# Early dense blocks, ten merge buffers on one semaphore each, backlog-first tile lists, and the last weight prefetch moved to the ACT queue

A Trainium2 kernel in raw Bass, reviewed for correctness before it was run.

## The reference

~~~python
import numpy as np
import jax
import jax.numpy as jnp
def _softmax(x, axis=-1):
    return jax.nn.softmax(x, axis=axis)
def _gelu(x):
    return jax.nn.gelu(x, approximate=True)
def _silu(x):
    return jax.nn.silu(x)
def _sigmoid(x):
    return jax.nn.sigmoid(x)
def _layernorm(x, axis=-1, eps=1e-05):
    m = jnp.mean(x, axis=axis, keepdims=True)
    v = jnp.var(x, axis=axis, keepdims=True)
    return (x - m) / jnp.sqrt(v + eps)
def _scatter_add(tgt, idx, src, axis=0):
    return tgt.at[idx].add(src)
def _segment_sum(src, seg, n):
    return jax.ops.segment_sum(src, seg, n)
kernel_name = 'mk_gnn_ffn_d1_gnn_r8_a15924'
def setup_inputs(seed: int=0):
    np.random.seed(seed)
    _w = jnp.asarray
    def _rec_inputs():
        import jax
        import jax.numpy as jnp
        _gk = jax.random.key(seed)
        x = -0.0003713 + 1 * jax.random.normal(jax.random.fold_in(_gk, 1), (6250, 256), jnp.float32)
        src = jax.random.randint(jax.random.fold_in(_gk, 2), (100000,), 0, 6250, jnp.int32)
        dst = jnp.minimum((6250 * jax.random.uniform(jax.random.fold_in(_gk, 3), (100000,)) ** 2.0).astype(jnp.int32), 49999)
        _o = jnp.argsort(dst, stable=True)
        src = src[_o]
        dst = dst[_o]
        return (x, src, dst)
    x, src, dst = _rec_inputs()
    def _L0_gnn_setup():
        import jax, jax.numpy as jnp
        import numpy as np
        N_NODES = 6250
        N_EDGES = 100000
        D_IN = 256
        D_OUT = 256
        key = jax.random.key(seed)
        k_feat, k_src, k_dst, k_ws, k_wn, k_b = jax.random.split(key, 6)
        feat = jax.random.normal(k_feat, (N_NODES, D_IN), dtype=jnp.float32)
        src = jax.random.randint(k_src, (N_EDGES,), 0, N_NODES)
        dst = jax.random.randint(k_dst, (N_EDGES,), 0, N_NODES)
        scale = 1.0 / np.sqrt(D_IN)
        W_self = jax.random.normal(k_ws, (D_IN, D_OUT), dtype=jnp.float32) * scale
        W_neigh = jax.random.normal(k_wn, (D_IN, D_OUT), dtype=jnp.float32) * scale
        b = jnp.zeros((D_OUT,), dtype=jnp.float32)
        return {'feat': feat, 'W_self': W_self, 'W_neigh': W_neigh, 'b': b, 'src': src, 'dst': dst}
    _L0_gnn_all = _L0_gnn_setup()
    _L0_gnn_in = {k: v for k, v in _L0_gnn_all.items() if k in ('W_self', 'W_neigh', 'b')}
    del _L0_gnn_all
    def _L0_ffn_setup():
        import jax, jax.numpy as jnp
        import numpy as np
        E = 8
        K = 2
        D = 256
        H = 512
        DOUT = 256
        EPS = 1e-05
        key = jax.random.key(seed)
        ks = jax.random.split(key, 9)
        s = 0.02
        return {'x': jax.random.normal(ks[0], (4, 1024, D), jnp.float32), 'gamma': 1.0 + 0.05 * jax.random.normal(ks[1], (D,), jnp.float32), 'beta': 0.05 * jax.random.normal(ks[2], (D,), jnp.float32), 'Wr': 0.01 * jax.random.normal(ks[3], (D, E), jnp.float32), 'br': jnp.zeros((E,), jnp.float32), 'W1': s * jax.random.normal(ks[4], (E, D, H), jnp.float32), 'b1': s * jax.random.normal(ks[5], (E, H), jnp.float32), 'W2': s * jax.random.normal(ks[6], (E, H, DOUT), jnp.float32), 'b2': s * jax.random.normal(ks[7], (E, DOUT), jnp.float32)}
    _L0_ffn_all = _L0_ffn_setup()
    _L0_ffn_in = {k: v for k, v in _L0_ffn_all.items() if k in ('gamma', 'beta', 'Wr', 'br', 'W1', 'b1', 'W2', 'b2')}
    del _L0_ffn_all
    return {'x': x, 'src': src, 'dst': dst, 'L0_gnn_W_self': _L0_gnn_in['W_self'], 'L0_gnn_W_neigh': _L0_gnn_in['W_neigh'], 'L0_gnn_b': _L0_gnn_in['b'], 'L0_ffn_gamma': _L0_ffn_in['gamma'], 'L0_ffn_beta': _L0_ffn_in['beta'], 'L0_ffn_Wr': _L0_ffn_in['Wr'], 'L0_ffn_br': _L0_ffn_in['br'], 'L0_ffn_W1': _L0_ffn_in['W1'], 'L0_ffn_b1': _L0_ffn_in['b1'], 'L0_ffn_W2': _L0_ffn_in['W2'], 'L0_ffn_b2': _L0_ffn_in['b2']}
def reference(x, src, dst, L0_gnn_W_self, L0_gnn_W_neigh, L0_gnn_b, L0_ffn_gamma, L0_ffn_beta, L0_ffn_Wr, L0_ffn_br, L0_ffn_W1, L0_ffn_b1, L0_ffn_W2, L0_ffn_b2):
    import jax
    import jax.numpy as jnp
    def _L0_gnn_ref(feat, W_self, W_neigh, b, src, dst):
        import jax, jax.numpy as jnp
        import numpy as np
        N_NODES = 6250
        N_EDGES = 100000
        D_IN = 256
        D_OUT = 256
        n = feat.shape[0]
        msg = feat[src]
        agg = jax.ops.segment_sum(msg, dst, num_segments=n)
        deg = jax.ops.segment_sum(jnp.ones_like(dst, dtype=feat.dtype), dst, num_segments=n)
        h_neigh = agg / jnp.maximum(deg, 1.0)[:, None]
        out = feat @ W_self + h_neigh @ W_neigh + b
        return out
    def _L0_ffn_ref(x, gamma, beta, Wr, br, W1, b1, W2, b2):
        import jax, jax.numpy as jnp
        import numpy as np
        E = 8
        K = 2
        D = 256
        H = 512
        DOUT = 256
        EPS = 1e-05
        mu = jnp.mean(x, axis=-1, keepdims=True)
        var = jnp.mean(jnp.square(x - mu), axis=-1, keepdims=True)
        xn = (x - mu) * jax.lax.rsqrt(var + EPS) * gamma + beta
        logits = jnp.einsum('bsd,de->bse', xn, Wr) + br
        top_vals, top_idx = jax.lax.top_k(logits, K)
        w = jax.nn.softmax(top_vals, axis=-1)
        w_full = jnp.einsum('bsk,bske->bse', w, jax.nn.one_hot(top_idx, E, dtype=w.dtype))
        y = jnp.zeros(x.shape[:-1] + (DOUT,), x.dtype)
        for e in range(E):
            h = jax.nn.gelu(jnp.einsum('bsd,dh->bsh', xn, W1[e]) + b1[e], approximate=False)
            y_e = jnp.einsum('bsh,hd->bsd', h, W2[e]) + b2[e]
            y = y + y_e * w_full[..., e, None]
        return y
    x = x + _L0_gnn_ref(_layernorm(x, axis=-1), L0_gnn_W_self, L0_gnn_W_neigh, L0_gnn_b, src, dst)
    x = x + _L0_ffn_ref(_layernorm(x, axis=-1)[None], L0_ffn_gamma, L0_ffn_beta, L0_ffn_Wr, L0_ffn_br, L0_ffn_W1, L0_ffn_b1, L0_ffn_W2, L0_ffn_b2)[0]
    return x
_drawn_inputs = setup_inputs
def setup_inputs(seed=0):
    import zlib
    import numpy as np
    out = dict(_drawn_inputs(seed))
    spreads = {'L0_gnn_b': (0.0, 0.1), 'L0_ffn_br': (0.0, 0.1)}
    factors = {'L0_ffn_gamma': 8.0, 'L0_ffn_beta': 6.89, 'L0_ffn_b1': 8.0, 'L0_ffn_b2': 6.081}
    for name, (base, spread) in spreads.items():
        noise = np.random.default_rng([zlib.crc32(name.encode()), seed]).standard_normal(out[name].shape)
        drawn = base * np.exp(spread * noise) if base else spread * noise
        out[name] = jnp.asarray(drawn.astype(out[name].dtype))
    for name, factor in factors.items():
        out[name] = (out[name] * factor).astype(out[name].dtype)
    return out
~~~

## The kernel before

This version passed the check below.

Parts that the change does not touch are left out, as marked.

~~~python
import math
from contextlib import ExitStack
import concourse.bass as bass
from concourse import mybir
P = 128
F32 = mybir.dt.float32
I32 = mybir.dt.int32
U32 = mybir.dt.uint32
ALU = mybir.AluOpType
ACT = mybir.ActivationFunctionType
AX = mybir.AxisListType
EPS = 1e-5
GT = 4
GS = 4
LC = 7
CHUNKS = (3, *[LC] * 6, 4)
AHEAD = 5
XF = 3
XP = 6
XR = 9
XW = 3
XY = 6
CONSTS = 20
EMPTY = 16
RAW = 4
DENSE_BLOCKS = ()
DENSE_GAP = (1.25, 2.4)
MERGE_CLAIMS = ((36, 12), (40, 16), (46, 20))
MERGE_BUFFERS = 5
FIRST_LIST = 4
LIST_STEP = 4
FINISH_GAP = 3.45
TILE_GAP = 1.75
BLOCK_STEPS = {"turn": (0, 0), "copy": (1, 0), "product": (2, 1), "x1": (3, 1), "root": (3, 1), "normal": (4, 2),
               "store": (4, 2), "second": (5, 2), "turn_normal": (5, 3), "copy_normal": (6, 3), "router": (7, 4),
               "choose": (8, 4), "shares": (8, 4), "place": (9, 5), "slots": (10, 5), "count": (11, 6), "list": (12, 6),
               "scatter": (13, 7)}
TILE_STEPS = {"turn": (0, 0), "copy": (1, 0), "hidden": (2, 1), "bias": (3, 1), "gelu": (3, 1), "result": (4, 2),
              "weigh": (5, 2), "add": (9, 5)}
DENSE_STEPS = {"hidden": 0, "bias": 1, "gelu": 1, "result": 2, "sum": 3}
# ... lines 41 to 104 left out
def build(nc, x, src, dst, w_self, w_neigh, b_gnn, gamma, beta, w_r, b_r, w1, b1, w2, b2, out):
    NP, D = x.shape
    NB = NP // P
    NT = src.shape[1]
    NG = NT // GT
    DK = D // P
    NE, _, H = w1.shape
    HK = H // P
    R = D + 2
    NJ_ALL = (2 * NP + NE * (P - 1)) // P
    CAP = NP + P
    first_of = [sum(CHUNKS[:c]) for c in range(len(CHUNKS) + 1)]
    LC_N = len(CHUNKS)
    assert first_of[-1] == NB and NG % GS == 0 and NJ_ALL <= P and DK == 2 and NE == 8
    done_at, block_at, dense_at, lists, tile_at, list_of, order, merges = plan(NB, NG, NE)
    NJ = len(list_of)
    EARLY = NE * len(DENSE_BLOCKS)
    UNITS = EARLY + NJ
    merge_buffer = [i % 2 if at is not None else i % MERGE_BUFFERS for i, (n, c, at) in enumerate(merges)]
    merge_use = [merge_buffer[:i].count(merge_buffer[i]) for i in range(len(merges))]
    STAGE_MERGES = len([at for n, c, at in merges if at is not None])
# ... lines 126 to 135 left out
    DENSE = max(block_at["router"][NB - 1], tile_at["hidden"][-1] + 1)
    END = max(tile_at["add"][-1] + 1, DENSE + NE + 1)
    table = nc.dram_tensor("feature_table", [NP, D], F32, kind="Internal").ap()
    node_rows = nc.dram_tensor("node_rows", [2 * NP + 3 * P, D], F32, kind="Internal").ap()
    rows_tab = nc.dram_tensor("expert_rows", [NE * CAP + EMPTY * P, R], F32, kind="Internal").ap()
# ... lines 141 to 143 left out
    with ExitStack() as ctx:
        def sb(name, shape, dt=F32):
            return ctx.enter_context(nc.sbuf_tensor(name, shape, dt))
        def sem(name):
            return ctx.enter_context(nc.semaphore(name))
        bank = [ctx.enter_context(nc.psum_tensor(f"bank{i}", [P, 512], F32)) for i in range(8)]
# ... lines 150 to 219 left out
        share = [sb(f"share{s}", [P, 1]) for s in range(2)]
        places = sb("places", [P, NE])
        chosen_place = sb("chosen_place", [P, 2, NE])
        slot_f = sb("slot_f", [P, 2])
        placed_so_far = sb("placed_so_far", [P, NE])
        cnt_i = sb("cnt_i", [1, NE], I32)
        full_i = sb("full_i", [1, NE], I32)
        fresh = sb("fresh", [1, NE])
        upto = sb("upto", [1, NE + 1])
        handed = sb("handed", [1, NE])
        tile_0 = sb("tile_0", [1, NE + 1])
        tile_d = sb("tile_d", [1, NE])
        reach = sb("reach", [1, NJ_ALL, NE])
        list_f = sb("list_f", [1, 2, NJ_ALL])
        list_i = sb("list_i", [1, NJ_ALL, 2], I32)
        end_i = sb("end_i", [1, NE], I32)
        spread = [sb(f"spread{c}", [P, NE]) for c in range(2)]
        two_shares = sb("two_shares", [P, 2])
        dense_t = dst_i[:, 0:DK * P].bitcast(F32).rearrange("p (k t) -> p k t", k=DK)
# ... lines 239 to 263 left out
        class Pass:
# ... lines 265 to 310 left out
            def nth(self, n):
                return rank[n] if self.planned else n
            def unit(self, j):
                return unit_of_tile[j] if self.planned else j
            def slot(self, n, depth):
                return n % depth if self.planned else 0
            def use(self, n, depth):
                return n // depth + 1 if self.planned else n + 1
            def freed(self, n, depth):
                return max(n - depth + 1, 0) if self.planned else n
        main, again = Pass("p", True), Pass("r", False)
        d_hidden, d_biased, d_gelu, d_result, d_sum, d_share, d_out = (
            sem(n) for n in ("d_hidden", "d_biased", "d_gelu", "d_result", "d_sum", "d_share", "d_out"))
        halved, merged = sem("halved"), sem("merged")
        merge_sems = [(s, 16) for s in x_in] + [(sem(f"merge_out{k}"), 0) for k in range(2 * MERGE_BUFFERS - len(x_in))]
        merge_in, merge_out = merge_sems[:MERGE_BUFFERS], merge_sems[MERGE_BUFFERS:]
        LAST = NB - 1
        block = ctx.enter_context(nc.Block())
        def nodes(t, b):
            return t[bass.ds(b * P, P), :]
        def blocks_in(t, step, ahead=0):
            return [n for n in range(NB) if block_at[step][n] - ahead == t]
        def routed_in(t, step):
            return [n for n in blocks_in(t, step) if n < LAST and n not in DENSE_BLOCKS]
        def tiles_in(t, step, ahead=0):
# ... lines 336 to 340 left out
        def merges_beside(e):
            return range(STAGE_MERGES + 3 * e, min(STAGE_MERGES + 3 * (e + 1), len(merges)))
        def tiles_put(hold, S, count):
            if S.planned:
                for k in range(2):
# ... lines 346 to 354 left out
        def _(sp):
# ... lines 356 to 364 left out
            for c in range(0, LC_N, 2):
                s = slice(first_of[c], first_of[c + 1])
                sp.dma_start(xs[:, s, :], x_v[:, s, :]).then_inc(x_in[c], 16)
            for c in range(LC_N):
                s = slice(first_of[c], first_of[c + 1])
# ... lines 370 to 381 left out
            def load_nodes(S, n, b):
                s = S.slot(n, XF)
                hold(S.x1_set, S.freed(n, XF))
                sp.dma_start(xf[s][:, :], nodes(x, b)).then_inc(S.node_in[s], 16)
                sp.dma_start(ff[s][:, :], nodes(table, b)).then_inc(S.node_in[s], 16)
            def load_pair(i):
                n, c, at = merges[i]
                k = merge_buffer[i]
                if k >= 2:
                    sp.wait_ge(summed, NG)
                out_sem, base = merge_out[k]
                sp.wait_ge(out_sem, base + 16 * merge_use[i])
                tiles_put(hold, main, lists[c][1])
                b = NB - 1 - n
                in_sem, _ = merge_in[k]
                sp.dma_start(merge_b[k], node_rows[2 * P * b:2 * P * (b + 1), :].rearrange("(p c) d -> p (c d)", c=2)).then_inc(in_sem, 16)
            def store_merged(i):
                k = merge_buffer[i]
                sp.wait_ge(merged, i + 1)
                out_sem, _ = merge_out[k]
                sp.dma_start(nodes(out, NB - 1 - merges[i][0]), merge_b[k][:, 0:D]).then_inc(out_sem, 16)
            def all_placed(S, n):
                if S.planned:
                    for m in range(max(rank[n] - XP + 1, 0), rank[n] + 1):
                        sp.wait_ge(S.scattered[m % XP], 32 * (m // XP + 1))
                else:
                    sp.wait_ge(S.scattered[0], 32 * (n + 1))
            def close_lists(S, n_lists):
                sp.wait_ge(S.listed, n_lists)
                for e0 in range(0, NE, 4):
                    ends = load_values(mybir.EngineType.SP, end_i[0:1, e0:e0 + 4], NE * CAP - P, **unchecked)
                    for e, end in enumerate(ends):
                        sp.dma_start(rows_tab[bass.ds(end, P), :], empty_row[:, e % 2, :]).then_inc(S.ends_out, 16)
                sp.wait_ge(S.ends_out, 16 * NE)
            def load_w1(e):
                w = (UNITS + e) % XW
                hold(main.hidden, UNITS + e - XW + 1)
                for k in range(DK):
                    sp.dma_start(w1_of[w][:, k, :], w1[e, k * P:(k + 1) * P, :]).then_inc(main.w1_in[w], 16)
            def load_early_w1(u):
                w = unit_of_dense[u] % XW
                hold(main.hidden, main.freed(unit_of_dense[u], XW))
                for k in range(DK):
                    sp.dma_start(w1_of[w][:, k, :], w1[u % NE, k * P:(k + 1) * P, :]).then_inc(main.w1_in[w], 16)
            def load_rows(S, j):
                s = S.slot(j, XR)
                tiles_put(hold, S, S.freed(j, XR))
                at, = load_values(mybir.EngineType.SP, list_i[0:1, bass.ds(j, 1), 1], NE * CAP + (EMPTY - 1) * P, **unchecked)
                sp.dma_start(row[s][:, :], rows_tab[bass.ds(at, P), :]).then_inc(S.row_in[s], 16)
            def load_w1_of(S, j):
                w = S.slot(S.unit(j), XW)
                hold(S.hidden, S.freed(S.unit(j), XW))
                e, = load_values(mybir.EngineType.SP, list_i[0:1, bass.ds(j, 1), 0], NE - 1, **unchecked)
                for k in range(DK):
                    sp.dma_start(w1_of[w][:, k, :], w1[bass.ds(e, 1), k * P:(k + 1) * P, :].rearrange("o p h -> p (o h)")).then_inc(S.w1_in[w], 16)
            load_nodes(main, 0, NB - 1)
            seen = -1
            for t in range(END):
# ... lines 440 to 459 left out
                for u in early_in(t, "sum", -1):
                    if u % NE == NE - 1:
                        d = u // NE
                        sp.wait_ge(d_sum, 2 * (u + 1))
                        sp.dma_start(nodes(out, NB - 1 - DENSE_BLOCKS[d]), x1_of(main, DENSE_BLOCKS[d])).then_inc(d_out, 16)
                for j in tiles_in(t, "hidden", 2):
                    load_w1_of(main, j)
                for j in tiles_in(t, "turn", 2):
                    c = list_of[j]
                    if c > seen:
                        if c == len(lists) - 1:
                            sp.wait_ge(trash_out, 16 * (EMPTY + 1))
                        all_placed(main, lists[c][0])
                        if c == len(lists) - 1:
                            close_lists(main, c + 1)
                        sp.wait_ge(main.listed, c + 1)
                        seen = c
                    load_rows(main, j)
            for e in range(XW):
                load_w1(e)
            for i in range(STAGE_MERGES, len(merges) + 3):
                if i < len(merges):
                    load_pair(i)
                if i >= STAGE_MERGES + 3:
                    store_merged(i - 3)
            sp.wait_ge(d_sum, 2 * (EARLY + NE))
            sp.dma_start(nodes(out, 0), agg[:, 0, 0:D]).then_inc(d_out, 16)
            for k, (out_sem, base) in enumerate(merge_out):
                sp.wait_ge(out_sem, base + 16 * merge_buffer.count(k))
            sp.wait_ge(d_out, 16 * (len(DENSE_BLOCKS) + 1))
            sp.wait_ge(miss_ready, 1)
            n_miss = sp.value_load(missed_i[0:1, 0:1], min_val=0, max_val=2 * NT * P)
            with sp.If(n_miss > 0):
                sp.dma_start(dst_i[:, :], dst).then_inc(dst_in, 16)
                sp.wait_ge(edges_done, 1)
                load_nodes(again, 0, 0)
                with sp.Fori(1, NB) as n:
                    load_nodes(again, n, n)
                all_placed(again, NB - 1)
                close_lists(again, 1)
                load_rows(again, 0)
                load_w1_of(again, 0)
                with sp.Fori(1, NJ_ALL) as j:
                    load_rows(again, j)
                    load_w1_of(again, j)
                def merge_again(n):
                    in_sem, _ = merge_in[0]
                    out_sem, base = merge_out[0]
                    sp.dma_start(merge_b[0], node_rows[bass.ds(n * (2 * P), 2 * P), :].rearrange("(p c) d -> p (c d)", c=2)).then_inc(in_sem, 16)
                    hold(merged, n + (len(merges) + 1))
                    sp.dma_start(nodes(out, n), merge_b[0][:, 0:D]).then_inc(out_sem, 16)
                    hold(out_sem, n * 16 + (base + 16 * (merge_buffer.count(0) + 1)))
                sp.wait_ge(again.y_put[0], 16 * NJ_ALL)
                merge_again(0)
                with sp.Fori(1, NB) as n:
                    merge_again(n)
        @block.gpsimd
        def _(pool):
            def hold(s, v):
                if isinstance(v, int) and v == 0:
                    return
# ... lines 521 to 523 left out
            precise = {"allow_small_or_imprecise_dtypes": True}
            pool.memset(ones[:, :], 1.0).then_inc(consts, 1)
            pool.iota(iota[:, :], [[1, P]], base=0, channel_multiplier=0, **precise).then_inc(consts, 1)
            pool.iota(iota_p[:, :], [[0, 1]], base=0, channel_multiplier=1, **precise).then_inc(consts, 1)
            pool.iota(node_i[:, :, :], [[2 * P, NB], [1, 2]], base=0, channel_multiplier=2).then_inc(consts, 1)
            pool.iota(caps[:, :], [[CAP, NE + 1]], base=0, channel_multiplier=0, **precise).then_inc(consts, 1)
            pool.iota(rows_128[:, :], [[P, P]], base=0, channel_multiplier=0, **precise).then_inc(consts, 1)
            pool.memset(half[:, :], 0.5).then_inc(consts, 1)
            pool.memset(signs[:, 0:1], 0.5).then_inc(consts, 1)
# ... lines 533 to 536 left out
            for q in range(3):
                pool.iota(empty_row[:, q, D + 1:R].bitcast(I32), [[0, 1]], base=2 * NP + q * P, channel_multiplier=1).then_inc(consts, 1)
            pool.memset(placed_so_far[:, :], 0.0).then_inc(consts, 1)
            pool.memset(handed[:, :], 0.0).then_inc(consts, 1)
            pool.memset(upto[:, :], 0.0).then_inc(consts, 1)
            pool.wait_ge(consts, 1)
            pool.affine_select(out=ident[:, :], in_=ones[:, :], compare_op=ALU.is_equal, fill=0.0,
                               base=0, pattern=[[-1, P]], channel_multiplier=1).then_inc(consts, 1)
            pool.affine_select(out=upper[:, :], in_=ones[:, :], compare_op=ALU.is_gt, fill=0.0,
                               base=0, pattern=[[1, P]], channel_multiplier=-1).then_inc(consts, 1)
            pool.memset(ring[:, :, D:D + 1], 1.0).then_inc(ring_ones, 1)
            def clear(lo, hi):
                for b in range(lo, hi):
                    pool.memset(agg[:, b, :], 0.0).then_inc(agg_zero, 1)
            def gather(t):
# ... lines 552 to 554 left out
                for i in range(GT):
                    k = g * GT + i
                    pool.indirect_dma_start(ring[:, q * GT + i, 0:D], None, x if t < RAW else table,
                                            bass.IndirectOffsetOnAxis(src_sb[:, k:k + 1], 0)).then_inc(gathered[q], 16)
            def scatter_rows(S, n):
                s = S.slot(S.nth(n), XP)
# ... lines 561 to 566 left out
                if S.planned:
                    tiles_put(hold, S, max(j - 1, 0))
                else:
                    hold(S.y_put[0], 16 * j)
                hold(S.y_set, j + 1)
                pool.indirect_dma_start(node_rows, bass.IndirectOffsetOnAxis(row[S.slot(j, XR)][:, D + 1:R].bitcast(I32), 0),
                                        y_out[S.slot(j, XY)][:, :], None).then_inc(S.y_put[S.slot(j, 2)], 16)
            def add_pair(i):
                k = merge_buffer[i]
                in_sem, base = merge_in[k]
                pool.wait_ge(in_sem, base + 16 * (merge_use[i] + 1))
                pool.tensor_tensor(merge_b[k][:, 0:D], merge_b[k][:, 0:D], merge_b[k][:, D:2 * D], ALU.add).then_inc(halved, 1)
            cleared = NB + 1 - (LC_N - 2) * LC
            clear(0, cleared)
            pool.wait_ge(src_in, 16)
            pool.wait_ge(ring_ones, 1)
            for c in range(LC_N - 2):
                if c < RAW:
                    gather(c)
                pool.wait_ge(stats_ready, c + 2)
# ... lines 587 to 599 left out
            with pool.If(n_miss > 0):
                pool.wait_ge(dst_in, 32)
                pool.memset(ring[:, 0, D:D + 1], 1.0).then_inc(ring_ones, 1)
                with pool.Fori(0, NT) as t:
                    pool.wait_ge(m_sum, NB * t + 1)
                    pool.tensor_copy(idx[:, 0:1], src_sb[:, bass.ds(t, 1)]).then_inc(m_idx, 1)
                    pool.wait_ge(m_idx, t + 1)
                    pool.sem_inc(gate_pool, 1)
                    pool.indirect_dma_start(ring[:, 0, 0:D], None, table,
                                            bass.IndirectOffsetOnAxis(idx[:, 0:1], 0)).then_inc(m_gathered, 16)
                scatter_rows(again, 0)
                with pool.Fori(1, NB) as n:
# ... lines 612 to 617 left out
        def _(act):
# ... lines 619 to 625 left out
            for c in range(1, LC_N, 2):
                s = slice(first_of[c], first_of[c + 1])
                act.dma_start(xs[:, s, :], x_v[:, s, :]).then_inc(x_in[c], 16)
            act.wait_ge(consts, CONSTS)
            def root_of(c):
# ... lines 631 to 695 left out
                hold(S.row_turned, j + 1)
                for k in range(DK):
                    last = act.activation(row_t[s][:, k, :], turned_b[:, k * P:(k + 1) * P], ACT.Identity,
                                          bias=gb_sb[:, 1, k:k + 1], scale=gb_sb[:, 0, k:k + 1])
                last.then_inc(S.row_copied, 1)
            def gelu(S, u):
                s = S.slot(u, 2)
                hold(S.biased, u + 1)
                act.activation(hid[s], hid[s], ACT.Gelu).then_inc(S.gelu, 1)
            def dense_gelu(e):
                act.wait_ge(d_biased, e + 1)
                act.activation(hid[e % 2], hid[e % 2], ACT.Gelu).then_inc(d_gelu, 1)
                if e + XW < NE:
                    w = (UNITS + e) % XW
                    act.wait_ge(d_hidden, e + 1)
                    for k in range(DK):
                        act.dma_start(w1_of[w][:, k, :], w1[e + XW, k * P:(k + 1) * P, :]).then_inc(main.w1_in[w], 16)
            for t in range(END):
                for n in blocks_in(t, "copy"):
                    copy_sums(main, n)
                for j in tiles_in(t, "copy"):
                    copy_row(main, j)
                for u in early_in(t, "gelu"):
                    gelu(main, unit_of_dense[u])
                for j in tiles_in(t, "gelu"):
                    gelu(main, main.unit(j))
                for n in blocks_in(t, "copy_normal"):
                    copy_normal(main, n)
                for n in blocks_in(t, "shares"):
                    shares(main, n)
                for e in dense_in(t):
                    dense_gelu(e)
                for n in blocks_in(t, "root"):
                    root(main, n)
                for n in routed_in(t, "second"):
                    second_row(main, n)
# ... lines 732 to 751 left out
        def _(pe):
# ... lines 753 to 760 left out
            pe.wait_ge(base_ready, 1)
            pe.matmul(product_b[:, 0:NG], ones[0:1, :], base_f, start=True, stop=True).then_inc(base_bc, 1)
            pe.wait_ge(ring_ones, 1)
            def turn(to, rows_of):
# ... lines 765 to 780 left out
            def turn_sums(S, n, b):
# ... lines 782 to 786 left out
                if S.planned:
                    pe.wait_ge(added, max(done_at[n] + 1, block_at["turn"][n] - 1))
                    turn(sums_b[:, 0:D], agg[:, b, 0:D])
                else:
# ... lines 791 to 815 left out
                t = dense_t if S.planned and n in DENSE_BLOCKS else normal_t[S.slot(n, 2)]
                for k in range(DK):
                    last = pe.matmul(product_b[:, 0:NE], t[:, k, :], wr_sb[:, k, :],
                                     start=(k == 0), stop=(k == DK - 1))
                last.then_inc(S.routed, 1)
            def place(S, n):
                hold(S.chosen, n + 1)
                hold(S.acc_set, S.freed(S.nth(n), 1))
                if S.planned:
                    hold(S.c_list, max(12 * issued["count"] - 11, 0))
                pe.matmul(small_b[:, D + 16:D + 16 + NE], upper[:, :], both[S.slot(n, 2)][:, :], start=True, stop=False)
                pe.matmul(small_b[:, D + 16:D + 16 + NE], ones[:, :], placed_so_far[:, :], start=False, stop=True).then_inc(S.placed, 1)
            def count(S, c, n):
                pe.wait_ge(S.acc_set, S.nth(n) + 1)
                if c:
                    pe.wait_ge(S.listed, c)
                issued["count"] += 1
                pe.matmul(small_b[0:1, D + 32:D + 32 + NE], ones[:, 0:1], placed_so_far[:, :], start=True, stop=True).then_inc(S.counted, 1)
            def turn_row(S, j):
                hold(S.row_in[S.slot(j, XR)], 16 * S.use(j, XR))
                hold(S.row_copied, S.freed(j, 1))
                turn(turned_b, row[S.slot(j, XR)]).then_inc(S.row_turned, 1)
            def hidden(S, u, turned):
                w = S.slot(u, XW)
                hold(S.w1_in[w], 16 * DK * S.use(u, XW))
                hold(S.biased, S.freed(u, 1))
                for c in range(HK):
                    for k in range(DK):
                        last = pe.matmul(hidden_b[:, c * P:(c + 1) * P], w1_of[w][:, k, c * P:(c + 1) * P],
                                         turned[:, k, :], start=(k == 0), stop=(k == DK - 1))
                last.then_inc(S.hidden, 1)
            def hidden_of_rows(S, j):
                hold(S.row_copied, j + 1)
# ... lines 849 to 876 left out
            def dense_hidden(e):
                w = (UNITS + e) % XW
                if e == 0:
                    pe.wait_ge(main.normal_copied, NB)
                    pe.wait_ge(main.biased, UNITS)
                pe.wait_ge(main.w1_in[w], 16 * DK * ((UNITS + e) // XW + 1))
                if e >= 2:
                    pe.wait_ge(d_biased, e - 1)
# ... lines 885 to 899 left out
            for t in range(END):
# ... lines 901 to 904 left out
                for u in early_in(t, "hidden"):
                    if u % NE == 0:
                        pe.wait_ge(main.normal_copied, DENSE_BLOCKS[u // NE] + 1)
                    hidden(main, unit_of_dense[u], dense_t)
                for j in tiles_in(t, "hidden"):
# ... lines 910 to 935 left out
                if t == 3:
                    pe.wait_ge(miss_sum, 1)
                    pe.matmul(small_b[0:1, 0:1], n_missed[:, 0:1], ones[:, 0:1], start=True, stop=True).then_inc(miss_bc, 1)
            pe.wait_ge(miss_ready, 1)
            n_miss = pe.value_load(missed_i[0:1, 0:1], min_val=0, max_val=2 * NT * P)
# ... lines 941 to 970 left out
        def _(dve):
# ... lines 972 to 1024 left out
            def raw_scales(t):
# ... lines 1026 to 1028 left out
                dve.scalar_tensor_tensor(out=nmr[:, lo:hi], in0=mv[:, lo:hi, 0], scalar=-1.0, in1=rstd[:, lo:hi],
                                         op0=ALU.mult, op1=ALU.mult).then_inc(stats_ready, 1)
            def one_hots(t):
                g, q = NG - 1 - t, t % GS
# ... lines 1033 to 1084 left out
            def degrees(S, n, b):
                s = S.slot(n, 2)
                after = linker(S.c_degree, 3 * n, 3)
                if S.planned:
                    dve.wait_ge(added, min(block_at["turn"][n], NG))
                else:
                    dve.tensor_copy(sums_again, agg[:, bass.ds(b, 1), 0:D].rearrange("p o d -> p (o d)")).then_inc(S.sums_set, 1)
                after(dve.tensor_scalar(ninv[s][:, :], agg[:, bass.ds(b, 1), D], 1.0, None, ALU.max))
                after(dve.reciprocal(ninv[s][:, :], ninv[s][:, :]))
# ... lines 1094 to 1109 left out
            def normal(S, n):
# ... lines 1111 to 1118 left out
                dve.tensor_scalar(rows[p][:, 0, 0:D], x1, nmv[s2][:, 0:1], nscale[s2][:, 0:1],
                                  ALU.subtract, ALU.mult).then_inc(S.normal, 1)
            def choose(S, n):
                s = S.slot(n, 2)
# ... lines 1123 to 1127 left out
                after(dve.max(top[s][:, :], logits[s][:, :]))
                dve.tensor_tensor(lead[s][:, :], top[s][:, 0:1], top[s][:, 1:2], ALU.subtract).then_inc(S.lead_set, 1)
                after(dve.max_index(top_i[s][:, :], top[s][:, :], logits[s][:, :]))
                after(dve.tensor_copy(top_f[s][:, :], top_i[s][:, 0:2]))
# ... lines 1132 to 1134 left out
            def slots(S, n, b):
# ... lines 1136 to 1141 left out
                dve.tensor_tensor(placed_so_far[:, :], placed_so_far[:, :], both[s2][:, :], ALU.add).then_inc(S.acc_set, 1)
                after(dve.tensor_reduce(slot_f[:, :], chosen_place[:, :, :], AX.X, ALU.add))
                dve.tensor_copy(slot_i[s][:, :], slot_f[:, :])
                dve.tensor_copy(rows[s][:, :, D + 1].bitcast(I32), node_i[:, bass.ds(b, 1), :].rearrange("p o c -> p (o c)"))
                hold(S.shared, n + 1)
                dve.scalar_tensor_tensor(out=rows[s][:, :, D], in0=signs[:, :], scalar=share[s2][:, 0:1], in1=half[:, :],
                                         op0=ALU.mult, op1=ALU.add).then_inc(S.rows_set, 1)
            def hand_out(S, c, first, upto_n, whole):
                k = upto_n - first
                after = linker(S.c_list, 12 * c, 12)
                dve.wait_ge(S.counted, c + 1)
                counts = small_b[0:1, D + 32:D + 32 + NE]
                if S.planned and lists[c][0] in [m for n, m in MERGE_CLAIMS]:
                    dve.tensor_copy(snap[:, [m for n, m in MERGE_CLAIMS].index(lists[c][0]), :], counts)
                if whole:
                    dve.tensor_tensor(end_i[:, :], counts, caps[0:1, 0:NE], ALU.add)
                    after(dve.tensor_scalar(full_i[:, :], counts, float(P - 1), None, ALU.add))
                else:
                    after(dve.tensor_copy(full_i[:, :], counts))
                after(dve.tensor_scalar(full_i[:, :], full_i[:, :], 7, None, ALU.arith_shift_right))
                after(dve.tensor_tensor(fresh[:, :], full_i[:, :], handed[:, :], ALU.subtract))
                after(dve.tensor_tensor_scan(upto[:, 1:], ones[0:1, 0:NE], fresh[:, :], 0.0, ALU.mult, ALU.add))
                after(dve.tensor_scalar(upto[:, 1:], upto[:, 1:], float(k), None, ALU.min))
                after(dve.tensor_tensor(fresh[:, :], handed[:, :], upto[:, 0:NE], ALU.subtract))
                dve.tensor_tensor(handed[:, :], fresh[:, :], upto[:, 1:], ALU.add)
                dve.tensor_copy(tile_0[:, NE:], caps[0:1, NE:])
                after(dve.scalar_tensor_tensor(out=tile_0[:, 0:NE], in0=fresh[:, :], scalar=float(P), in1=caps[0:1, 0:NE],
                                               op0=ALU.mult, op1=ALU.add))
                dve.tensor_tensor(tile_d[:, :], tile_0[:, 1:], tile_0[:, 0:NE], ALU.subtract)
                after(dve.tensor_tensor(reach[:, 0:k, :], iota[0:1, 0:k].unsqueeze(2).broadcast_to([1, k, NE]),
                                        upto[:, 1:].unsqueeze(1).broadcast_to([1, k, NE]), ALU.is_ge))
                after(dve.tensor_reduce(list_f[:, 0, 0:k], reach[:, 0:k, :], AX.X, ALU.add))
                dve.tensor_scalar(list_i[:, first:upto_n, 0], list_f[:, 0, 0:k], float(NE - 1), None, ALU.min)
                after(dve.tensor_tensor(reach[:, 0:k, :], reach[:, 0:k, :], tile_d[:, :].unsqueeze(1).broadcast_to([1, k, NE]), ALU.mult))
                after(dve.tensor_reduce(list_f[:, 1, 0:k], reach[:, 0:k, :], AX.X, ALU.add))
                after(dve.scalar_tensor_tensor(out=list_f[:, 1, 0:k], in0=rows_128[:, 0:k], scalar=tile_0[:, 0:1], in1=list_f[:, 1, 0:k],
                                               op0=ALU.add, op1=ALU.add))
                dve.tensor_scalar(list_i[:, first:upto_n, 1], list_f[:, 1, 0:k], float(NE * CAP + (EMPTY - 1) * P), None, ALU.min).then_inc(S.listed, 1)
            def merge_claim(k):
                link(dve.scalar_tensor_tensor(out=fresh[:, :], in0=handed[:, :], scalar=float(P), in1=snap[:, k, :],
                                              op0=ALU.mult, op1=ALU.is_lt))
                link(dve.tensor_reduce(late[:, k:k + 1], fresh[:, :], AX.X, ALU.add))
                if k == len(MERGE_CLAIMS) - 1:
                    link(dve.tensor_reduce(late[:, k + 1:k + 2], late[:, 0:k + 1], AX.X, ALU.add))
                    dve.tensor_tensor(missed_i[:, :], late[:, k + 1:k + 2], n_missed[0:1, 1:2], ALU.add).then_inc(miss_ready, 1)
            def add_pair(i):
                k = merge_buffer[i]
                in_sem, base = merge_in[k]
                dve.wait_ge(in_sem, base + 16 * (merge_use[i] + 1))
                dve.tensor_tensor(merge_b[k][:, 0:D], merge_b[k][:, 0:D], merge_b[k][:, D:2 * D], ALU.add).then_inc(halved, 1)
            def add_x1(i):
                m = merge_b[merge_buffer[i]][:, 0:D]
                dve.wait_ge(halved, i + 1)
                dve.tensor_tensor(m, m, x1_of(main, merges[i][0]), ALU.add).then_inc(merged, 1)
            def expert(j):
                return load_values(mybir.EngineType.DVE, list_i[0:1, bass.ds(j, 1), 0], NE - 1, **unchecked)[0]
            def hidden_bias(S, u, e):
                hold(S.result, S.freed(u, 2))
# ... lines 1200 to 1203 left out
            def weighted(S, j, e):
# ... lines 1205 to 1208 left out
                after(dve.tensor_tensor(y[:, :], result_b[:, 0:D], b2_sb[:, bass.ds(e, 1), :].rearrange("p o d -> p (o d)"),
                                        ALU.add))
                dve.tensor_scalar(y[:, :], y[:, :], row[S.slot(j, XR)][:, D:D + 1], None, ALU.mult).then_inc(S.y_set, 1)
            dense_hidden_b, dense_result_b = (hidden_b, bank[0]), (result_b, bank[1])
            def dense_shares(n, first):
# ... lines 1214 to 1222 left out
            def early_sum(u):
# ... lines 1224 to 1226 left out
                dve.scalar_tensor_tensor(out=y, in0=b2_sb[:, e, :], scalar=spread[1][:, e:e + 1], in1=y,
                                         op0=ALU.mult, op1=ALU.add).then_inc(d_sum, 1)
                dve.wait_ge(d_sum, 2 * u + 1)
                dve.wait_ge(main.result, unit_of_dense[u] + 1)
                dve.scalar_tensor_tensor(out=y, in0=result_b[:, 0:D], scalar=spread[1][:, e:e + 1], in1=y,
                                         op0=ALU.mult, op1=ALU.add).then_inc(d_sum, 1)
            def dense_bias(e):
                if e == 0:
                    dve.wait_ge(main.result, UNITS)
                if e >= 2:
                    dve.wait_ge(d_result, e - 1)
# ... lines 1238 to 1240 left out
            def dense_sum(e):
                y = x1_of(main, LAST)
                dve.wait_ge(d_sum, 2 * (EARLY + e))
                dve.scalar_tensor_tensor(out=y, in0=b2_sb[:, e, :], scalar=spread[1][:, e:e + 1], in1=y,
                                         op0=ALU.mult, op1=ALU.add).then_inc(d_sum, 1)
                dve.wait_ge(d_sum, 2 * (EARLY + e) + 1)
                dve.wait_ge(d_result, e + 1)
                dve.scalar_tensor_tensor(out=y, in0=dense_result_b[e % 2][:, 0:D], scalar=spread[1][:, e:e + 1], in1=y,
                                         op0=ALU.mult, op1=ALU.add).then_inc(d_sum, 1)
            of_tile, window_of = {}, {}
            for t in range(END):
# ... lines 1252 to 1317 left out
            with dve.If(n_miss > 0):
# ... lines 1319 to 1349 left out
                finish_again(0)
                with dve.Fori(1, NB) as n:
                    finish_again(n)
                hand_out(again, 0, 0, NJ_ALL, True)
                dve.wait_ge(again.listed, 1)
                tile_again(0)
                with dve.Fori(1, NJ_ALL) as j:
                    tile_again(j)
                def merge_again(n):
                    in_sem, base = merge_in[0]
                    m = merge_b[0]
                    hold(in_sem, n * 16 + (base + 16 * (merge_buffer.count(0) + 1)))
                    dve.tensor_tensor(m[:, 0:D], m[:, 0:D], m[:, D:2 * D], ALU.add).then_inc(halved, 1)
                    hold(halved, n + (len(merges) + 1))
                    dve.tensor_tensor(m[:, 0:D], m[:, 0:D], x1_of(again, n), ALU.add).then_inc(merged, 1)
                merge_again(0)
                with dve.Fori(1, NB) as n:
                    merge_again(n)
def kernel(x, src, dst, L0_gnn_W_self, L0_gnn_W_neigh, L0_gnn_b, L0_ffn_gamma, L0_ffn_beta, L0_ffn_Wr, L0_ffn_br,
           L0_ffn_W1, L0_ffn_b1, L0_ffn_W2, L0_ffn_b2):
    import numpy as np
# ... lines 1371 to 1391 left out
    for name, a in arrays.items():
        a = np.ascontiguousarray(a)
        feeds[f"in_{name}"] = a
        args[name] = nc.dram_tensor(f"in_{name}", a.shape, mybir.dt.from_np(a.dtype), kind="ExternalInput").ap()
    out = nc.dram_tensor("out", (n_pad + P, d), F32, kind="ExternalOutput").ap()
# ... lines 1397 to 1400 left out
~~~

## The change

Four early node blocks (0, 3, 6, 9) are computed densely, so the experts have work before the first tile lists exist. More output blocks are merged while tiles are still running, under five coverage claims. The merge ring grows from five to ten buffers, with loads and stores of a buffer counted on one semaphore. `hand_out` now serves experts that hold more than one waiting tile first, so old rows leave sooner. The first three weight loads of the final dense block move from SP to ACT, each issued as soon as its slot is free.

~~~diff
--- before.py
+++ after.py
@@ -22,13 +22,14 @@
 XY = 6
 CONSTS = 20
 EMPTY = 16
 RAW = 4
-DENSE_BLOCKS = ()
+DENSE_BLOCKS = (0, 3, 6, 9)
 DENSE_GAP = (1.25, 2.4)
-MERGE_CLAIMS = ((36, 12), (40, 16), (46, 20))
-MERGE_BUFFERS = 5
-FIRST_LIST = 4
+MERGE_CLAIMS = ((28, 14), (32, 18), (36, 20), (40, 26), (46, 31))
+MERGE_BUFFERS = 10
+MERGE_BEHIND = 6
+FIRST_LIST = 8
 LIST_STEP = 4
 FINISH_GAP = 3.45
 TILE_GAP = 1.75
 BLOCK_STEPS = {"turn": (0, 0), "copy": (1, 0), "product": (2, 1), "x1": (3, 1), "root": (3, 1), "normal": (4, 2),
@@ -225,8 +226,10 @@
         cnt_i = sb("cnt_i", [1, NE], I32)
         full_i = sb("full_i", [1, NE], I32)
         fresh = sb("fresh", [1, NE])
         upto = sb("upto", [1, NE + 1])
+        given = sb("given", [1, NE])
+        rest_upto = sb("rest_upto", [1, NE + 1])
         handed = sb("handed", [1, NE])
         tile_0 = sb("tile_0", [1, NE + 1])
         tile_d = sb("tile_d", [1, NE])
         reach = sb("reach", [1, NJ_ALL, NE])
@@ -321,10 +324,9 @@
         main, again = Pass("p", True), Pass("r", False)
         d_hidden, d_biased, d_gelu, d_result, d_sum, d_share, d_out = (
             sem(n) for n in ("d_hidden", "d_biased", "d_gelu", "d_result", "d_sum", "d_share", "d_out"))
         halved, merged = sem("halved"), sem("merged")
-        merge_sems = [(s, 16) for s in x_in] + [(sem(f"merge_out{k}"), 0) for k in range(2 * MERGE_BUFFERS - len(x_in))]
-        merge_in, merge_out = merge_sems[:MERGE_BUFFERS], merge_sems[MERGE_BUFFERS:]
+        merge_io = [(s, 16) for s in x_in] + [(sem(f"merge_io{k}"), 0) for k in range(MERGE_BUFFERS - len(x_in))]
         LAST = NB - 1
         block = ctx.enter_context(nc.Block())
         def nodes(t, b):
             return t[bass.ds(b * P, P), :]
@@ -388,19 +390,18 @@
                 n, c, at = merges[i]
                 k = merge_buffer[i]
                 if k >= 2:
                     sp.wait_ge(summed, NG)
-                out_sem, base = merge_out[k]
-                sp.wait_ge(out_sem, base + 16 * merge_use[i])
+                io, base = merge_io[k]
+                sp.wait_ge(io, base + 32 * merge_use[i])
                 tiles_put(hold, main, lists[c][1])
                 b = NB - 1 - n
-                in_sem, _ = merge_in[k]
-                sp.dma_start(merge_b[k], node_rows[2 * P * b:2 * P * (b + 1), :].rearrange("(p c) d -> p (c d)", c=2)).then_inc(in_sem, 16)
+                sp.dma_start(merge_b[k], node_rows[2 * P * b:2 * P * (b + 1), :].rearrange("(p c) d -> p (c d)", c=2)).then_inc(io, 16)
             def store_merged(i):
                 k = merge_buffer[i]
                 sp.wait_ge(merged, i + 1)
-                out_sem, _ = merge_out[k]
-                sp.dma_start(nodes(out, NB - 1 - merges[i][0]), merge_b[k][:, 0:D]).then_inc(out_sem, 16)
+                io, _ = merge_io[k]
+                sp.dma_start(nodes(out, NB - 1 - merges[i][0]), merge_b[k][:, 0:D]).then_inc(io, 16)
             def all_placed(S, n):
                 if S.planned:
                     for m in range(max(rank[n] - XP + 1, 0), rank[n] + 1):
                         sp.wait_ge(S.scattered[m % XP], 32 * (m // XP + 1))
@@ -412,13 +413,8 @@
                     ends = load_values(mybir.EngineType.SP, end_i[0:1, e0:e0 + 4], NE * CAP - P, **unchecked)
                     for e, end in enumerate(ends):
                         sp.dma_start(rows_tab[bass.ds(end, P), :], empty_row[:, e % 2, :]).then_inc(S.ends_out, 16)
                 sp.wait_ge(S.ends_out, 16 * NE)
-            def load_w1(e):
-                w = (UNITS + e) % XW
-                hold(main.hidden, UNITS + e - XW + 1)
-                for k in range(DK):
-                    sp.dma_start(w1_of[w][:, k, :], w1[e, k * P:(k + 1) * P, :]).then_inc(main.w1_in[w], 16)
             def load_early_w1(u):
                 w = unit_of_dense[u] % XW
                 hold(main.hidden, main.freed(unit_of_dense[u], XW))
                 for k in range(DK):
@@ -474,19 +470,17 @@
                             close_lists(main, c + 1)
                         sp.wait_ge(main.listed, c + 1)
                         seen = c
                     load_rows(main, j)
-            for e in range(XW):
-                load_w1(e)
-            for i in range(STAGE_MERGES, len(merges) + 3):
+            for i in range(STAGE_MERGES, len(merges) + MERGE_BEHIND):
                 if i < len(merges):
                     load_pair(i)
-                if i >= STAGE_MERGES + 3:
-                    store_merged(i - 3)
+                if i >= STAGE_MERGES + MERGE_BEHIND:
+                    store_merged(i - MERGE_BEHIND)
             sp.wait_ge(d_sum, 2 * (EARLY + NE))
             sp.dma_start(nodes(out, 0), agg[:, 0, 0:D]).then_inc(d_out, 16)
-            for k, (out_sem, base) in enumerate(merge_out):
-                sp.wait_ge(out_sem, base + 16 * merge_buffer.count(k))
+            for k, (io, base) in enumerate(merge_io):
+                sp.wait_ge(io, base + 32 * merge_buffer.count(k))
             sp.wait_ge(d_out, 16 * (len(DENSE_BLOCKS) + 1))
             sp.wait_ge(miss_ready, 1)
             n_miss = sp.value_load(missed_i[0:1, 0:1], min_val=0, max_val=2 * NT * P)
             with sp.If(n_miss > 0):
@@ -502,14 +496,13 @@
                 with sp.Fori(1, NJ_ALL) as j:
                     load_rows(again, j)
                     load_w1_of(again, j)
                 def merge_again(n):
-                    in_sem, _ = merge_in[0]
-                    out_sem, base = merge_out[0]
-                    sp.dma_start(merge_b[0], node_rows[bass.ds(n * (2 * P), 2 * P), :].rearrange("(p c) d -> p (c d)", c=2)).then_inc(in_sem, 16)
+                    io, base = merge_io[0]
+                    sp.dma_start(merge_b[0], node_rows[bass.ds(n * (2 * P), 2 * P), :].rearrange("(p c) d -> p (c d)", c=2)).then_inc(io, 16)
                     hold(merged, n + (len(merges) + 1))
-                    sp.dma_start(nodes(out, n), merge_b[0][:, 0:D]).then_inc(out_sem, 16)
-                    hold(out_sem, n * 16 + (base + 16 * (merge_buffer.count(0) + 1)))
+                    sp.dma_start(nodes(out, n), merge_b[0][:, 0:D]).then_inc(io, 16)
+                    hold(io, n * 32 + (base + 32 * (merge_buffer.count(0) + 1)))
                 sp.wait_ge(again.y_put[0], 16 * NJ_ALL)
                 merge_again(0)
                 with sp.Fori(1, NB) as n:
                     merge_again(n)
@@ -572,10 +565,10 @@
                 pool.indirect_dma_start(node_rows, bass.IndirectOffsetOnAxis(row[S.slot(j, XR)][:, D + 1:R].bitcast(I32), 0),
                                         y_out[S.slot(j, XY)][:, :], None).then_inc(S.y_put[S.slot(j, 2)], 16)
             def add_pair(i):
                 k = merge_buffer[i]
-                in_sem, base = merge_in[k]
-                pool.wait_ge(in_sem, base + 16 * (merge_use[i] + 1))
+                io, base = merge_io[k]
+                pool.wait_ge(io, base + 32 * merge_use[i] + 16)
                 pool.tensor_tensor(merge_b[k][:, 0:D], merge_b[k][:, 0:D], merge_b[k][:, D:2 * D], ALU.add).then_inc(halved, 1)
             cleared = NB + 1 - (LC_N - 2) * LC
             clear(0, cleared)
             pool.wait_ge(src_in, 16)
@@ -701,16 +694,18 @@
             def gelu(S, u):
                 s = S.slot(u, 2)
                 hold(S.biased, u + 1)
                 act.activation(hid[s], hid[s], ACT.Gelu).then_inc(S.gelu, 1)
+            def load_w1(e):
+                w = (UNITS + e) % XW
+                for k in range(DK):
+                    act.dma_start(w1_of[w][:, k, :], w1[e, k * P:(k + 1) * P, :]).then_inc(main.w1_in[w], 16)
             def dense_gelu(e):
                 act.wait_ge(d_biased, e + 1)
                 act.activation(hid[e % 2], hid[e % 2], ACT.Gelu).then_inc(d_gelu, 1)
                 if e + XW < NE:
-                    w = (UNITS + e) % XW
                     act.wait_ge(d_hidden, e + 1)
-                    for k in range(DK):
-                        act.dma_start(w1_of[w][:, k, :], w1[e + XW, k * P:(k + 1) * P, :]).then_inc(main.w1_in[w], 16)
+                    load_w1(e + XW)
             for t in range(END):
                 for n in blocks_in(t, "copy"):
                     copy_sums(main, n)
                 for j in tiles_in(t, "copy"):
@@ -718,8 +713,11 @@
                 for u in early_in(t, "gelu"):
                     gelu(main, unit_of_dense[u])
                 for j in tiles_in(t, "gelu"):
                     gelu(main, main.unit(j))
+                    if main.unit(j) >= UNITS - XW:
+                        act.wait_ge(main.hidden, main.unit(j) + 1)
+                        load_w1(main.unit(j) + XW - UNITS)
                 for n in blocks_in(t, "copy_normal"):
                     copy_normal(main, n)
                 for n in blocks_in(t, "shares"):
                     shares(main, n)
@@ -821,9 +819,9 @@
             def place(S, n):
                 hold(S.chosen, n + 1)
                 hold(S.acc_set, S.freed(S.nth(n), 1))
                 if S.planned:
-                    hold(S.c_list, max(12 * issued["count"] - 11, 0))
+                    hold(S.c_list, max(20 * issued["count"] - 19, 0))
                 pe.matmul(small_b[:, D + 16:D + 16 + NE], upper[:, :], both[S.slot(n, 2)][:, :], start=True, stop=False)
                 pe.matmul(small_b[:, D + 16:D + 16 + NE], ones[:, :], placed_so_far[:, :], start=False, stop=True).then_inc(S.placed, 1)
             def count(S, c, n):
                 pe.wait_ge(S.acc_set, S.nth(n) + 1)
@@ -1147,9 +1145,9 @@
                 dve.scalar_tensor_tensor(out=rows[s][:, :, D], in0=signs[:, :], scalar=share[s2][:, 0:1], in1=half[:, :],
                                          op0=ALU.mult, op1=ALU.add).then_inc(S.rows_set, 1)
             def hand_out(S, c, first, upto_n, whole):
                 k = upto_n - first
-                after = linker(S.c_list, 12 * c, 12)
+                after = linker(S.c_list, 20 * c, 20)
                 dve.wait_ge(S.counted, c + 1)
                 counts = small_b[0:1, D + 32:D + 32 + NE]
                 if S.planned and lists[c][0] in [m for n, m in MERGE_CLAIMS]:
                     dve.tensor_copy(snap[:, [m for n, m in MERGE_CLAIMS].index(lists[c][0]), :], counts)
@@ -1159,10 +1157,19 @@
                 else:
                     after(dve.tensor_copy(full_i[:, :], counts))
                 after(dve.tensor_scalar(full_i[:, :], full_i[:, :], 7, None, ALU.arith_shift_right))
                 after(dve.tensor_tensor(fresh[:, :], full_i[:, :], handed[:, :], ALU.subtract))
-                after(dve.tensor_tensor_scan(upto[:, 1:], ones[0:1, 0:NE], fresh[:, :], 0.0, ALU.mult, ALU.add))
+                after(dve.tensor_scalar(given[:, :], fresh[:, :], -1.0, 0.0, ALU.add, ALU.max))
+                after(dve.tensor_tensor_scan(upto[:, 1:], ones[0:1, 0:NE], given[:, :], 0.0, ALU.mult, ALU.add))
                 after(dve.tensor_scalar(upto[:, 1:], upto[:, 1:], float(k), None, ALU.min))
+                dve.tensor_copy(rest_upto[:, 0:1], upto[:, NE:])
+                after(dve.tensor_tensor(given[:, :], upto[:, 1:], upto[:, 0:NE], ALU.subtract))
+                after(dve.tensor_tensor(fresh[:, :], fresh[:, :], given[:, :], ALU.subtract))
+                after(dve.tensor_tensor_scan(rest_upto[:, 1:], ones[0:1, 0:NE], fresh[:, :], 0.0, ALU.mult, ALU.add))
+                after(dve.tensor_scalar(rest_upto[:, 1:], rest_upto[:, 1:], rest_upto[:, 0:1], float(k), ALU.add, ALU.min))
+                after(dve.tensor_tensor(fresh[:, :], rest_upto[:, 1:], rest_upto[:, 0:NE], ALU.subtract))
+                after(dve.tensor_tensor(given[:, :], given[:, :], fresh[:, :], ALU.add))
+                after(dve.tensor_tensor_scan(upto[:, 1:], ones[0:1, 0:NE], given[:, :], 0.0, ALU.mult, ALU.add))
                 after(dve.tensor_tensor(fresh[:, :], handed[:, :], upto[:, 0:NE], ALU.subtract))
                 dve.tensor_tensor(handed[:, :], fresh[:, :], upto[:, 1:], ALU.add)
                 dve.tensor_copy(tile_0[:, NE:], caps[0:1, NE:])
                 after(dve.scalar_tensor_tensor(out=tile_0[:, 0:NE], in0=fresh[:, :], scalar=float(P), in1=caps[0:1, 0:NE],
@@ -1185,10 +1192,10 @@
                     link(dve.tensor_reduce(late[:, k + 1:k + 2], late[:, 0:k + 1], AX.X, ALU.add))
                     dve.tensor_tensor(missed_i[:, :], late[:, k + 1:k + 2], n_missed[0:1, 1:2], ALU.add).then_inc(miss_ready, 1)
             def add_pair(i):
                 k = merge_buffer[i]
-                in_sem, base = merge_in[k]
-                dve.wait_ge(in_sem, base + 16 * (merge_use[i] + 1))
+                io, base = merge_io[k]
+                dve.wait_ge(io, base + 32 * merge_use[i] + 16)
                 dve.tensor_tensor(merge_b[k][:, 0:D], merge_b[k][:, 0:D], merge_b[k][:, D:2 * D], ALU.add).then_inc(halved, 1)
             def add_x1(i):
                 m = merge_b[merge_buffer[i]][:, 0:D]
                 dve.wait_ge(halved, i + 1)
@@ -1355,11 +1362,11 @@
                 tile_again(0)
                 with dve.Fori(1, NJ_ALL) as j:
                     tile_again(j)
                 def merge_again(n):
-                    in_sem, base = merge_in[0]
+                    io, base = merge_io[0]
                     m = merge_b[0]
-                    hold(in_sem, n * 16 + (base + 16 * (merge_buffer.count(0) + 1)))
+                    hold(io, n * 32 + (base + 32 * merge_buffer.count(0) + 16))
                     dve.tensor_tensor(m[:, 0:D], m[:, 0:D], m[:, D:2 * D], ALU.add).then_inc(halved, 1)
                     hold(halved, n + (len(merges) + 1))
                     dve.tensor_tensor(m[:, 0:D], m[:, 0:D], x1_of(again, n), ALU.add).then_inc(merged, 1)
                 merge_again(0)
~~~

## The check

The check is the build for the chip, then a run in the instruction-level simulator with its race detector on. The run must end, and the outputs must be finite and agree with the reference within bounds. The ways it can end:

A. it passes
B. a data race: two accesses to the same memory (SBUF, PSUM or DRAM) that nothing orders, a PSUM bank conflict among them
C. a semaphore race: a wait that different increments can meet, or an increment or clear that is not ordered with a wait and can change what the wait sees
D. deadlock or hang: instructions wait on each other for ever, whether the build finds the cycle, the simulator stops, or the run times out
E. NaN or inf turns up in an output or on the way
F. wrong values: finite, but they differ from the reference by more than the check allows
G. a read of memory that was never written or still holds another tile's data, or an access out of bounds
H. the build refuses the kernel: no space, an operand or instruction that the hardware rules do not allow, or a check of the builder such as low-precision accumulation
I. the chip stops the program with an error

## The review, before the run

**Merge semaphores.**
- A load of buffer k waits `base + 32 * merge_use[i]` and adds 16.
- `add_pair` waits `base + 32 * merge_use[i] + 16`.
- The store is issued after `merged >= i + 1` and adds the second 16, so the next load sees exactly `32 * (use + 1)`.
- A store cannot precede its own add, so no wait can be met by the wrong DMA.
- Eight semaphores are `x_in` with base 16 and two are new with base 0. That makes ten, as before.
- The drain waits `base + 32 * count`. The fallback starts there: DVE waits +16 and SP waits +32, per `n * 32`. These agree.

**Merge depth.**
- Before `load_pair(i)`, stores up to i-7 have been issued. Reuse of buffers 2 to 9 needs the store of i-10, so SP cannot block itself there.
- Stage merges use buffers 0 and 1, and `merge_use` counts both kinds of use.
- Buffers 2 to 9 wait for `summed >= NG`.
- Their definition is not shown. If they overlay the gather ring, eight buffers of 512 floats need 4096, and 16 × 257 = 4112 are there. The fallback's renewed memset of `ring[:, 0, D:D + 1]` fits that reading.
- With four dense blocks, 44 merges remain. If those covered by the last claim (block 31 and below) are all staged, 28 are staged and 16 are left, under the 24 that three per expert allow.

**`hand_out`.**
- Counting the `after(...)` calls gives one for `full_i`, then 19 more ending at the `list_f` sum. That is 20, matching `linker(S.c_list, 20 * c, 20)`.
- `place` waits `20 * issued - 19`, the first link of the newest list, so its read of the PSUM counts is over.
- The copy into `rest_upto[:, 0:1]` is unlinked, but a linked instruction follows before it is read. The existing `tile_0[:, NE:]` copy already relies on this.
- Every column of `rest_upto` and `given` is written before it is read. `upto[:, 0]` keeps its zero.
- Arithmetic: the first share totals g = min(k, Σmax(fresh-1, 0)). The rest is capped at k after adding g, so the total is min(k, Σfresh), as before. `upto` is rebuilt by a scan, so tile addresses and `handed` stay consistent.

**Weights on ACT.**
- For u ≥ UNITS-3, e = u+3-UNITS and (UNITS+e) % 3 = u % 3, the slot that unit u used.
- `act.wait_ge(main.hidden, main.unit(j) + 1)` orders the DMA after PE's reads of that slot.
- That hidden product had itself waited for all earlier `w1_in` increments. PE's later wait `16 * DK * ((UNITS + e) // XW + 1)` is right.
- The last three units must be routed tiles. That holds if the early dense units come well before the last list.

**Dense early path.**
- EARLY becomes 32. `d_sum` offsets, the final wait of 80, and `d_out` at 16 × 5 follow from it.
- `dense_t` is one buffer over `dst_i`, so block 3 must not replace it before block 0's eight units finish, nor make ACT wait on PE work placed later.
- If the gaps share a unit, eight units at 1.25 take 10.0 and three blocks at 3.45 take 10.35, so the spacing fits. The guarding wait is in code not shown.

**Claims: least trusted.**
- `snap` is written only when `lists[c][0]` equals 14, 18, 20, 26 or 31. A missing list position would leave a row of `snap` unwritten.
- If a claim is false for this data, a merge could read `node_rows` before the scatter. The fallback would repair the output, but the race detector could still object.
- The positions look read off the plan, and backlog-first order favours the claims. The plan's code is not visible.

**Space and numerics.** `given` and `rest_upto` need 68 bytes per partition, and `snap` grows a little. The new values are small integers, exact in fp32.

Every visible count closes. The remaining risk lies in the schedule.

A 0.63, B 0.10, C 0.04, D 0.09, E 0.01, F 0.03, G 0.05, H 0.04, I 0.01.
Forecast: A.

## The result

The version read memory that it had not written, or went out of bounds.

~~~text
RuntimeError: Attempt to read data for sbuf tensor snap (id: 115) accessed memory that's uninitialized
~~~

## The repair

A later version passed the same check. Against the failing version:

~~~diff
--- before.py
+++ after.py
@@ -19,19 +19,19 @@
 XP = 6
 XR = 9
 XW = 3
 XY = 6
 CONSTS = 20
 EMPTY = 16
 RAW = 4
 DENSE_BLOCKS = (0, 3, 6, 9)
 DENSE_GAP = (1.25, 2.4)
-MERGE_CLAIMS = ((28, 14), (32, 18), (36, 20), (40, 26), (46, 31))
+MERGE_CLAIMS = ((28, 12), (32, 16), (36, 20), (40, 24), (42, 28), (46, 32))
 MERGE_BUFFERS = 10
 MERGE_BEHIND = 6
 FIRST_LIST = 8
 LIST_STEP = 4
 FINISH_GAP = 3.45
 TILE_GAP = 1.75
 BLOCK_STEPS = {"turn": (0, 0), "copy": (1, 0), "product": (2, 1), "x1": (3, 1), "root": (3, 1), "normal": (4, 2),
                "store": (4, 2), "second": (5, 2), "turn_normal": (5, 3), "copy_normal": (6, 3), "router": (7, 4),
                "choose": (8, 4), "shares": (8, 4), "place": (9, 5), "slots": (10, 5), "count": (11, 6), "list": (12, 6),
~~~

## Why

**The fault.** `MERGE_CLAIMS` names list positions that the plan does not make. Each pair's second number is compared with a list's own position in `hand_out`:

`if S.planned and lists[c][0] in [m for n, m in MERGE_CLAIMS]:`
`dve.tensor_copy(snap[:, [m for n, m in MERGE_CLAIMS].index(lists[c][0]), :], counts)`

This is the only visible line that fills a row of `snap`. Where no list has the claimed position, the test is false and the copy is never emitted. No assertion or fallback write is visible.

**The arithmetic.** The change sets `FIRST_LIST = 8` and keeps `LIST_STEP = 4`. Taken at their names, these put lists at 8, 12, 16, 20, 24, 28, 32 and so on. The claims ask for 14, 18, 20, 26 and 31.

| Row k | Claim | On the lists | Row written |
|---|---|---|---|
| 0 | (28, 14) | no | no |
| 1 | (32, 18) | no | no |
| 2 | (36, 20) | yes, 8 + 3·4 | yes |
| 3 | (40, 26) | no | no |
| 4 | (46, 31) | no | no |

The version before had `FIRST_LIST = 4` and claims at 12, 16 and 20. These are 4 + 2·4, 4 + 3·4 and 4 + 4·4, so every row was filled.

**The read.** `merge_claim(k)` reads the row whether or not it was filled:

`link(dve.scalar_tensor_tensor(out=fresh[:, :], in0=handed[:, :], scalar=float(P), in1=snap[:, k, :],`

By this count four of the five rows hold no data, so the first `merge_claim` on such a row gives the message about `sbuf tensor snap`. If the claims are checked in order, that is row 0. The message names the tensor, not the row.

**The repair.** It changes only `MERGE_CLAIMS`. The second numbers become 12, 16, 20, 24, 28 and 32, all of the form 8 + 4·i. Each now matches a list, so each row of `snap` receives that list's expert counts before `merge_claim` compares them with `handed`.

This cures the fault and does not merely silence the check. The comparison now uses real counts, where a memset of `snap` to zero would have left the claims of the unfilled rows unchecked.

The pair (42, 28) brings the claims to six. Filling the rows needs aligned positions, not a sixth claim. Five claims moved down to the list at or before, such as `((28, 12), (32, 16), (36, 20), (40, 24), (46, 28))`, would fill all rows by the same arithmetic (not run).

**What has nothing to do with it.** The `merge_io` semaphores, the ten buffers, `MERGE_BEHIND`, the new `hand_out` arithmetic, the link count of 20, `load_w1` on ACT and the four dense blocks all stand unchanged in the version that passed.

**What the evidence does not settle.** The body of `plan`, the declaration of `snap` and the calls of `merge_claim` are left out above. That lists stand exactly every four blocks is inferred from the two constants, from the earlier claims and from the repaired positions. Whether a claim at 14, 18, 26 or 31 would have held for this data is also open.

## On a chip

By the code, harm is possible: `merge_claim` would compare `handed * P` with whatever the unwritten rows held, and the result goes through `late` into `missed_i`. Large leftovers would start the fallback whether or not a claim had failed, and small ones would pass a claim unchecked, so that a merge which ran too early could go unrepaired. No page or run shown tells what unwritten SBUF holds on a chip.

## The review in hindsight

The review named the mechanism and chose another letter. Its claims paragraph, marked least trusted, says "A missing list position would leave a row of `snap` unwritten", which is the failure that came. It then set the point aside with "The positions look read off the plan", noted that the plan's code is not visible, and gave G 0.05.

That sentence was assumed, not counted. The change itself prints `FIRST_LIST = 8` and `LIST_STEP = 4`. Counting 8, 12, 16, 20, 24, 28, 32 and looking for 14, 18, 20, 26 and 31 finds only 20. The old values made the comparison plainer: with a first list at 4 and the same step, the old claims 12, 16 and 20 all fell on lists.

The merge depth paragraph counted staged merges up to "block 31 and below" under an explicit "if", and that count was sound; it did not ask whether 31 is a list position. Four of the five new claims (14, 18, 26 and 31) are not multiples of four, which was reason to doubt them.

The checks of the merge semaphores, the link count, the list arithmetic and the weight slots were right. All of that code is unchanged in the version that passed.

## What to carry to other kernels

When a table of constants is matched by equality or membership against positions generated elsewhere, list the generated positions and look up every entry. A match that guards a write while the read is unconditional turns each miss into a read of unwritten memory where nothing else writes the place, with nothing to say so at the write. If a change edits both the table and the constants that generate the positions, count them out again. An assertion that every claimed position is a list position would catch it at build time (not run).
